# A change to a kernel

A Trainium2 kernel in raw Bass. Each change is traced through the code before it is run; then its result is given, and at the end why.

## The inputs

The reference program's inputs, by name, type and shape:

~~~text
x: float32 [16, 256, 128]
ctx_1024: float32 [16, 64, 128]
L0_xattn_Wq: float32 [128, 128]
L0_xattn_bq: float32 [128]
L0_xattn_Wk: float32 [128, 128]
L0_xattn_bk: float32 [128]
L0_xattn_Wv: float32 [128, 128]
L0_xattn_bv: float32 [128]
L0_xattn_Wo: float32 [128, 128]
L0_xattn_bo: float32 [128]
L0_ffn_Wr: float32 [128, 8]
L0_ffn_br: float32 [8]
L0_ffn_W1: float32 [8, 128, 512]
L0_ffn_b1: float32 [8, 512]
L0_ffn_W2: float32 [8, 512, 128]
L0_ffn_b2: float32 [8, 128]
~~~

## The kernel

This version passes the check below. Parts that the changes do not touch are left out, as marked.

~~~python
import numpy as np
import concourse.bass as bass
from concourse import mybir
from contextlib import ExitStack
F32 = mybir.dt.float32
F32R = mybir.dt.float32r
U32 = mybir.dt.uint32
ALU = mybir.AluOpType
ACT = mybir.ActivationFunctionType
AX_X = mybir.AxisListType.X
P = 128
HEADS = 16
HG = 4
GROUPS = HEADS // HG
PARTS = 3
EPS = 1e-5
_WIDTHS = [("ident", P), ("wq_t", P), ("wk_t", P), ("wv_t", P), ("wo_t", P), ("bv_row", P), ("bo_row", P),
           ("wr", 8), ("br_row", 8), ("bq_col", 1), ("bk_col", 1), ("k_mask", HG), ("v_mask", 64), ("head_sel", HEADS)]
COL = {}
_at = 0
for _name, _w in _WIDTHS:
    COL[_name] = (_at, _at + _w)
    _at += _w
CONST_W = _at
def xattn_moe_kernel(nc, x, ctx_t, consts, experts, out):
    B, TOK, D = x.shape
    KEYS = ctx_t.shape[2] // 2
    QT = TOK // P
    HD = D // HEADS
    FC = 4
    F = FC * P
    NE = experts.shape[0]
    GR = HG * HD
    SR = PARTS * GR
    MR = SR + HEADS
    GK = HG * KEYS
    PAIRS = HEADS // 2
    SCALE = 1.0 / float(np.sqrt(np.float32(HD)))
    assert D == P and QT == 2 and 2 * KEYS == P and SR == 96
    with ExitStack() as ctx:
        def sb(name, shape, dt=F32):
            return ctx.enter_context(nc.sbuf_tensor(name, shape, dt))
        def psum(name, shape):
            return ctx.enter_context(nc.psum_tensor(name, shape, F32))
        def sem(name):
            return ctx.enter_context(nc.semaphore(name))
        cst = sb("cst", [P, CONST_W])
# ... lines 48 to 58 stand in the diff
        ve2 = sb("ve2", [P, 2, QT, 1])
        xn1 = sb("xn1", [P, 2, QT, D])
        xn1_t = sb("xn1_t", [P, TOK])
        q_parts = sb("q_parts", [P, 2, PARTS, TOK], F32R)
        q_stack = sb("q_stack", [P, 2, GROUPS, TOK], F32R)
        k_parts = sb("k_parts", [P, PARTS, B * KEYS], F32R)
# ... lines 65 to 71 stand in the diff
        inv_sum = sb("inv_sum", [P, TOK])
# ... lines 73 to 79 stand in the diff
        route = sb("route", [1, NE])
        route_top = sb("route_top", [1, 8])
        expert_id = sb("expert_id", [1, 2, 8], U32)
        EW = F + FC + F + D
        ew = sb("ew", [P, 2, EW])
        hid_t = sb("hid_t", [P, FC, TOK])
        y_sb = sb("y_sb", [P, 2, QT, D])
        ps_max = [psum(f"ps_max{k}", [P, 512]) for k in range(2)]
        ps_pv = psum("ps_pv", [P, 2, TOK])
        ps_q = psum("ps_q", [P, 2, TOK])
        ps_o = psum("ps_o", [P, 2, TOK])
        ps_ring = [psum(f"ps_ring{k}", [P, 2, TOK]) for k in range(3)]
        def const(name):
            a, b = COL[name]
            return cst[:, a:b]
        def w1_of(par, c):
            return ew[:, par, c * P:(c + 1) * P]
        def b1_of(par, c):
            return ew[:, par, F + c:F + c + 1]
        def w2_of(par, c):
            return ew[:, par, F + FC + c * D:F + FC + (c + 1) * D]
        def b2_of(par):
            return ew[:, par, F + FC + F:EW]
        XLOADS = [0, 1, 4, 10, B]
        x_in = [sem(f"x_in{k}") for k in range(len(XLOADS) - 1)]
        cst_in = sem("cst_in")
        ctx_in = sem("ctx_in")
# ... lines 107 to 113 stand in the diff
        khi_copied = sem("khi_copied")
# ... lines 115 to 125 stand in the diff
        st2_raw = sem("st2_raw")
        st2_done = sem("st2_done")
        xn2_done = sem("xn2_done")
        route_done = sem("route_done")
        top_done = sem("top_done")
# ... lines 131 to 138 stand in the diff
        xn2t_done = sem("xn2t_done")
        k_proj = sem("k_proj")
        v_proj = sem("v_proj")
        tr1_done = sem("tr1_done")
        q_proj = sem("q_proj")
# ... lines 144 to 149 stand in the diff
        logit_done = sem("logit_done")
        up_done = sem("up_done")
# ... lines 152 to 164 stand in the diff
        def pipeline(engine, step, after_step=None):
            def peeled(t):
                step(0, t, lambda k: 0 <= t + k < B, lambda k: t + k)
                if after_step and t in after_step:
                    after_step[t]()
            for t in range(-1, 5):
                peeled(t)
            with engine.Fori(2, B // 2 - 1) as i:
                for j in (1, 2):
                    step(i, j, lambda k: True, lambda k: 4)
            for t in range(B - 1, LAST):
                peeled(t)
        block = ctx.enter_context(nc.Block())
        @block.sync
        def _(sp):
            def load_x(k):
                a, b = XLOADS[k], XLOADS[k + 1]
                sp.dma_start(x_sb[:, a:b], x[a:b].rearrange("b (p q) d -> p b q d", q=QT)).then_inc(x_in[k], 16)
            load_x(0)
            load_x(1)
            load_x(2)
            load_x(3)
            sp.wait_ge(khi_done, 2)
            sp.wait_ge(khi_copied, 4)
            for g in range(GROUPS):
                sp.dma_start(k_stack[:, g, :], k_parts[GR * g:GR * (g + 1)].bitcast(F32)).then_inc(kstack_in, 16)
            def step(i, j, has, age):
# ... lines 192 to 197 stand in the diff
                    for g in range(GROUPS):
                        sp.dma_start(q_stack[0:SR, par, g, :].bitcast(F32),
                                     q_parts[GR * g:GR * (g + 1), par].bitcast(F32)).then_inc(qstack_in[par], 16)
                if has(-1):
                    n, par = 2 * i + j - 1, (j - 1) % 2
                    sp.wait_ge(maxt_done, n + 1)
# ... lines 204 to 221 stand in the diff
            pipeline(sp, step)
            for par in range(2):
                sp.wait_ge(y_out[par], 16 * (B // 2))
        @block.gpsimd
# ... lines 226 to 233 stand in the diff
                pool.wait_ge(ve_done, n + 1)
# ... lines 235 to 242 stand in the diff
                        pool.wait_ge(x1_done, n - 1)
# ... lines 244 to 249 stand in the diff
                        pool.wait_ge(s_done, GROUPS * (n - 1))
                    for g in range(GROUPS):
                        nc.gpsimd.tensor_tensor(
                            k_diag[0:SR, par, g * GK:(g + 1) * GK].rearrange("r (h k) -> r h k", h=HG),
# ... lines 254 to 270 stand in the diff
                pool.wait_ge(kstack_in, 16 * GROUPS)
                for k in range(1, len(x_in)):
                    pool.wait_ge(x_in[k], 16)
            pipeline(pool, step, {-1: rest_loaded})
        @block.scalar
        def _(act):
            act.dma_start(cst[:], consts).then_inc(cst_in, 16)
            act.dma_start(ctx_sb[:], ctx_t.rearrange("b p k -> p b k")).then_inc(ctx_in, 16)
            act.wait_ge(cst_in, 16)
            for c in range(2):
                act.wait_ge(k_proj, c + 1)
                nc.scalar.activation(k_parts[:, 0, c * 512:(c + 1) * 512], ps_max[c][:], ACT.Identity,
                                     bias=const("bk_col")).then_inc(khi_done, 1)
            def exp_group(i, j, g):
                n = 2 * i + j
                act.wait_ge(s_done, GROUPS * n + g + 1)
                nc.scalar.activation(probs_t[:, 2 * g:2 * g + 2, :], ps_ring[(2 + g) % 3][:], ACT.Exp,
                                     scale=SCALE).then_inc(exp_done, 1)
            def step(i, j, has, age):
                if has(0):
                    n, u, par = 2 * i + j, i + j // 2, j % 2
# ... lines 292 to 309 stand in the diff
                        nc.scalar.activation(hid_t[:, c, :], ps_ring[c // 2][:, c % 2, :], ACT.Relu,
                                             bias=b1_of(par, c)).then_inc(hid_done, 1)
                if has(1):
                    n = 2 * i + j + 1
                    act.wait_ge(tr1_done, n + 1)
                    if age(1) >= 1:
                        act.wait_ge(q_proj, n)
                    nc.scalar.copy(xn1_t[:], ps_q[:, 0, :]).then_inc(xn1t_done, 1)
# ... lines 318 to 336 stand in the diff
            ident = const("ident")
            pe.wait_ge(cst_in, 16)
            pe.wait_ge(ctx_in, 16)
            for c in range(2):
                nc.tensor.matmul(ps_max[c][:], const("wk_t"), ctx_sb[:, c * (B // 2):(c + 1) * (B // 2), 0:KEYS],
                                 start=True, stop=True).then_inc(k_proj, 1)
            def project_v():
                for n in range(B):
                    bank = ([ps_o] + ps_ring)[n // 4].rearrange("p a t -> p (a t)")
                    mm = nc.tensor.matmul(bank[:, (n % 4) * D:(n % 4 + 1) * D],
                                          ctx_sb[:, n, :], const("wv_t"), start=True, stop=True)
                    if n % 4 == 3:
                        mm.then_inc(v_proj, 1)
                pe.wait_ge(v_ready, 4)
            def scores_for_max(i, j, q, age):
                n, par = 2 * i + j, j % 2
                for half in range(2):
                    use = 2 * q + half
                    if age >= 1 or use >= 2:
                        pe.wait_ge(max_done, 4 * n + use - 1)
                    for g in (2 * half, 2 * half + 1):
                        mm = nc.tensor.matmul(ps_max[half][:, (g % 2) * GK:(g % 2 + 1) * GK],
                                              q_stack[0:SR, par, g, q * P:(q + 1) * P],
                                              k_diag[0:SR, par, g * GK:(g + 1) * GK], start=True, stop=True)
                    mm.then_inc(smax_done, 1)
            def scores_t(i, j, g, age, ffn_before):
                n, par = 2 * i + j, j % 2
                if g == 0 and age >= 1:
                    pe.wait_ge(exp_done, 4 * n)
                if g in (1, 2):
# ... lines 367 to 373 stand in the diff
                    mm = nc.tensor.matmul(ps_ring[(2 + g) % 3][:, c, :],
                                          k_diag[0:MR, par, (2 * g + c) * P:(2 * g + c + 1) * P],
                                          q_stack[0:MR, par, g, :], start=True, stop=True)
                mm.then_inc(s_done, 1)
# ... lines 378 to 398 stand in the diff
                    pe.wait_ge(qstack_in[par], 16 * GROUPS * (u + 1))
                    pe.wait_ge(kdiag_done, GROUPS * (n + 1))
                    scores_for_max(i, j - 1, 0, age(-1))
                if has(0):
                    n = 2 * i + j
# ... lines 404 to 456 stand in the diff
                    if has(-1):
# ... lines 458 to 494 stand in the diff
            dve.wait_ge(x_in[0], 16)
            dve.wait_ge(cst_in, 16)
            def prepare_k():
                a, b = COL["head_sel"]
                for par in range(2):
                    nc.vector.tensor_copy(
                        k_diag[SR:MR, par, :].rearrange("r (h k) -> r h k", h=HEADS),
                        cst[SR:MR, a:b].unsqueeze(2).to_broadcast([HEADS, HEADS, KEYS])).then_inc(sel_done, 1)
                for c in range(2):
                    cols = slice(c * 512, (c + 1) * 512)
                    dve.wait_ge(khi_done, c + 1)
                    nc.vector.scalar_tensor_tensor(
                        out=k_parts[:, 2, cols], in0=ps_max[c][:], scalar=const("bk_col"),
                        in1=k_parts[:, 0, cols].bitcast(F32), op0=ALU.add, op1=ALU.subtract).then_inc(khi_copied, 1)
                    nc.vector.tensor_copy(k_parts[:, 1, cols], k_parts[:, 0, cols].bitcast(F32)
                                          ).then_inc(khi_copied, 1)
                for k in range(1, len(x_in)):
                    dve.wait_ge(x_in[k], 16)
            def prepare_v():
                for c in range(4):
                    dve.wait_ge(v_proj, c + 1)
                    bank = ([ps_o] + ps_ring)[c]
                    nc.vector.tensor_tensor(v_sb[:, 4 * c:4 * (c + 1), :],
                                            bank.rearrange("p a (b d) -> p (a b) d", d=D),
# ... lines 519 to 533 stand in the diff
                nc.vector.tensor_reduce(negmax[:, par, q, half * 8:(half + 1) * 8],
# ... lines 535 to 554 stand in the diff
                    for q in range(QT):
# ... lines 556 to 589 stand in the diff
                    dve.wait_ge(o_proj, n + 1)
                    dve.wait_ge(xbo_done, n + 1)
                    if age(-2) >= 2:
                        dve.wait_ge(x1b2_done, n - 1)
                        dve.wait_ge(xn2_done, QT * (n - 1))
                    nc.vector.tensor_tensor(x1[:, par], ps_o[:, 0, :].rearrange("p (q d) -> p q d", q=QT),
                                            x_bo[:, par], ALU.add).then_inc(x1_done, 1)
                    dve.wait_ge(x1_done, n + 1)
                    for q in range(QT):
# ... lines 599 to 640 stand in the diff
    import concourse.bacc as _bacc
    from concourse.bass_utils import run_bass_kernel_spmd as _run
    a = {k: np.asarray(v) for k, v in inputs.items()}
    x, ctx = a["x"], a["ctx_1024"]
    B, TOK, D = x.shape
    KEYS = ctx.shape[1]
    W1, W2 = a["L0_ffn_W1"], a["L0_ffn_W2"]
    NE, _, F = W1.shape
    HD = D // HEADS
    f32 = np.float32
    order = np.arange(D).reshape(2, 4, 2, HD).transpose(1, 0, 2, 3).reshape(D)
    parts = {name: np.zeros((P, b - a_), f32) for name, (a_, b) in COL.items()}
    parts["ident"][:] = np.eye(P, dtype=f32)
    parts["wq_t"][:] = a["L0_xattn_Wq"].T
    parts["wk_t"][:] = a["L0_xattn_Wk"].T
    parts["wv_t"][:] = a["L0_xattn_Wv"].T[:, order]
    parts["wo_t"][:] = a["L0_xattn_Wo"].T[order]
    parts["bv_row"][:] = a["L0_xattn_bv"][order][None]
    parts["bo_row"][:] = a["L0_xattn_bo"][None]
    parts["wr"][:] = a["L0_ffn_Wr"]
    parts["br_row"][:] = a["L0_ffn_br"][None]
    parts["bq_col"][:, 0] = a["L0_xattn_bq"]
    parts["bk_col"][:, 0] = a["L0_xattn_bk"]
    rows = np.arange(PARTS * HG * HD)
    parts["k_mask"][rows, rows // (PARTS * HD)] = 1.0
    col = np.arange(64)
    parts["v_mask"][:] = ((col % 32) // 8)[None] == (2 * (col // 32))[None] + (np.arange(P) // KEYS)[:, None]
    parts["head_sel"][rows.size:rows.size + HEADS] = np.eye(HEADS, dtype=f32)
    consts = np.concatenate([parts[name] for name in COL], axis=1)
    experts = np.concatenate([
        W1,
        a["L0_ffn_b1"].reshape(NE, F // P, P).transpose(0, 2, 1),
        W2.reshape(NE, F // P, P, D).transpose(0, 2, 1, 3).reshape(NE, P, F // P * D),
        np.broadcast_to(a["L0_ffn_b2"][:, None, :], (NE, P, D)),
    ], axis=2)
    arrays = {"x": x, "ctx_t": np.concatenate([ctx, ctx], axis=1).transpose(0, 2, 1), "consts": consts, "experts": experts}
    nc = _bacc.Bacc("TRN2", target_bir_lowering=False, num_devices=1)
    in_map, args = {}, []
    for name in _ARGS:
        v = np.ascontiguousarray(arrays[name])
        in_map[f"in_{name}"] = v
        args.append(nc.dram_tensor(f"in_{name}", v.shape, mybir.dt.from_np(v.dtype), kind="ExternalInput").ap())
    args.append(nc.dram_tensor("out_y", x.shape, F32, kind="ExternalOutput").ap())
# ... lines 684 to 686 left out
~~~

## The check

Each version is built for the chip and then run in the instruction-level simulator with its race detector on. The run must end, and the outputs must be finite and agree with the reference within bounds. A version can fail by a data race, a semaphore race, a deadlock, NaN or inf, wrong values, a read of memory that it has not written, or a refusal by the build. The simulator fills memory that was never written with NaN and refuses most reads of bytes that still belong to an earlier tile. The race detector takes semaphore waits and drains, with what follows from them, as order. Queue order serves between TensorE's matmuls and transposes, except in the row-tile case below; on another engine it does not order a compute instruction's write after an earlier compute instruction's read, whatever the distance. It also counts as data races, when nothing orders them, two engines on one PSUM bank and 32-partition quadrant, reads included; two matmuls from different row tiles of one tiling mode into one bank and quadrant; and two Pool instructions in which different Q7 cores both read or both write the same 16 partitions, the cores being counted from each operand's start partition. A wait on an engine's compute instruction covers its earlier compute instructions. Most reads of SBUF or PSUM bytes last written under another tensor's name are refused, padding included.

## Change 1, to the kernel above

~~~diff
--- before.py
+++ after.py
@@ -48,11 +48,14 @@
         ctx_sb = sb("ctx_sb", [P, B, 2 * KEYS])
         x_sb = sb("x_sb", [P, B, QT, D])
         minus_half = sb("minus_half", [P, QT])
+        minus_one = sb("minus_one", [P, QT])
         eps_sb = sb("eps_sb", [P, QT])
         stats1 = sb("stats1", [P, 2, QT, 6])
         mv1 = sb("mv1", [P, 2, QT, 2])
         rstd1 = sb("rstd1", [P, 2, QT, 1])
         ve1 = sb("ve1", [P, 2, QT, 1])
+        nm1 = sb("nm1", [P, 2, QT, 1])
+        shift1 = sb("shift1", [P, 2, QT, 1])
         stats2 = sb("stats2", [P, 2, QT, 6])
         mv2 = sb("mv2", [P, 2, QT, 2])
         rstd2 = sb("rstd2", [P, 2, QT, 1])
@@ -65,7 +68,7 @@
         k_stack = sb("k_stack", [SR, GROUPS, B * KEYS])
         k_diag = sb("k_diag", [P, 2, GROUPS * GK], F32R)
         v_sb = sb("v_sb", [P, B, D])
-        v_diag = sb("v_diag", [P, PAIRS, 32])
+        v_diag = sb("v_diag", [P, 2, PAIRS, 32])
         negmax = sb("negmax", [P, 2, QT, HEADS])
         negmax_t = sb("negmax_t", [HEADS, 2, TOK], F32R)
         probs_t = sb("probs_t", [P, PAIRS, TOK])
@@ -73,7 +76,7 @@
         attn_t = sb("attn_t", [P, TOK])
         x_bo = sb("x_bo", [P, 2, QT, D])
         x1 = sb("x1", [P, 2, QT, D])
-        x1_b2 = sb("x1_b2", [P, 2, QT, D])
+        x1_b2 = sb("x1_b2", [P, QT, D])
         xn2 = sb("xn2", [P, 2, QT, D])
         xn2_t = sb("xn2_t", [P, 2, TOK])
         tok_sum = sb("tok_sum", [P, 2])
@@ -107,7 +110,8 @@
         kstack_in = sem("kstack_in")
         qstack_in = [sem(f"qstack_in{k}") for k in range(2)]
         max_in = [sem(f"max_in{k}") for k in range(2)]
-        expert_in = [sem(f"expert_in{k}") for k in range(2)]
+        up_in = [sem(f"up_in{k}") for k in range(2)]
+        down_in = [sem(f"down_in{k}") for k in range(2)]
         y_out = [sem(f"y_out{k}") for k in range(2)]
         passed = [sem("sp_passed"), sem("dve_passed")]
         sel_done = sem("sel_done")
@@ -115,11 +119,8 @@
         v_ready = sem("v_ready")
         st1_raw = sem("st1_raw")
         st1_done = sem("st1_done")
-        xn1_done = sem("xn1_done")
         max_done = sem("max_done")
-        qhi_copied = sem("qhi_copied")
         q_done = sem("q_done")
-        vdiag_done = sem("vdiag_done")
         inv_done = sem("inv_done")
         attn_done = sem("attn_done")
         x1_done = sem("x1_done")
@@ -131,8 +132,10 @@
         id_done = sem("id_done")
         y_done = sem("y_done")
         khi_done = sem("khi_done")
+        xn1_done = sem("xn1_done")
         xn1t_done = sem("xn1t_done")
         qhi_done = sem("qhi_done")
+        qhi_copied = sem("qhi_copied")
         maxt_done = sem("maxt_done")
         hid_done = sem("hid_done")
         exp_done = sem("exp_done")
@@ -144,6 +147,7 @@
         smax_done = sem("smax_done")
         tmax_done = sem("tmax_done")
         s_done = sem("s_done")
+        sum_done = sem("sum_done")
         pv_done = sem("pv_done")
         o_proj = sem("o_proj")
         tr2_done = sem("tr2_done")
@@ -152,13 +156,16 @@
         down_done = sem("down_done")
         half_set = sem("half_set")
         ve1_done = sem("ve1_done")
+        nm1_done = sem("nm1_done")
         rstd1_done = sem("rstd1_done")
+        shift1_done = sem("shift1_done")
+        vdiag_done = sem("vdiag_done")
         xbo_done = sem("xbo_done")
         kdiag_done = sem("kdiag_done")
         x1b2_done = sem("x1b2_done")
         ve2_done = sem("ve2_done")
         rstd2_done = sem("rstd2_done")
-        LAST = B + 3
+        LAST = B + 4
         def hold(engine, i):
             if not isinstance(i, int):
                 engine.sem_inc(passed[engine is nc.vector], 1)
@@ -192,6 +199,7 @@
                 if has(0):
                     n, u, par = 2 * i + j, i + j // 2, j % 2
                     sp.wait_ge(q_done, n + 1)
+                    sp.wait_ge(qhi_copied, n + 1)
                     hold(sp, i)
                     if age(0) >= 2:
                         sp.wait_ge(s_done, GROUPS * (n - 1))
@@ -204,18 +212,20 @@
                     sp.dma_start(q_stack[SR:MR, par].bitcast(F32),
                                  negmax_t[:, par, :].bitcast(F32).unsqueeze(1).to_broadcast([HEADS, GROUPS, TOK])
                                  ).then_inc(max_in[par], 16)
-                if has(-2):
-                    n, par = 2 * i + j - 2, (j - 2) % 2
-                    if age(-2) >= 2:
+                if has(-3):
+                    n, par = 2 * i + j - 3, (j - 3) % 2
+                    sp.wait_ge(id_done, n + 1)
+                    hold(sp, i)
+                    if age(-3) >= 2:
                         sp.wait_ge(down_done, n - 1)
                         sp.wait_ge(x1b2_done, n - 1)
-                    sp.wait_ge(id_done, n + 1)
-                    hold(sp, i)
+                        hold(sp, i)
                     e = sp.value_load(expert_id[0:1, par, 0:1], min_val=0, max_val=NE - 1)
-                    sp.dma_start(ew[:, par, :], experts[bass.ds(e, 1)].rearrange("o p c -> p (o c)")
-                                 ).then_inc(expert_in[par], 16)
-                if has(-3):
-                    n, par = 2 * i + j - 3, (j - 3) % 2
+                    for a, b, landed in ((0, F + FC, up_in), (F + FC, EW, down_in)):
+                        sp.dma_start(ew[:, par, a:b], experts[bass.ds(e, 1), :, a:b].rearrange("o p c -> p (o c)")
+                                     ).then_inc(landed[par], 16)
+                if has(-4):
+                    n, par = 2 * i + j - 4, (j - 4) % 2
                     sp.wait_ge(y_done, n + 1)
                     sp.dma_start(out[bass.ds(n, 1)].rearrange("b (p q) d -> p (b q d)", q=QT),
                                  y_sb[:, par].rearrange("p q d -> p (q d)")).then_inc(y_out[par], 16)
@@ -226,8 +236,8 @@
         def _(pool):
             nc.gpsimd.memset(minus_half[:], -0.5).then_inc(half_set, 1)
             nc.gpsimd.memset(eps_sb[:], EPS).then_inc(half_set, 1)
-            def rsqrt(i, j, mv, ve, rstd, st_done, ve_done, rstd_done):
-                n, par = 2 * i + j, j % 2
+            nc.gpsimd.memset(minus_one[:], -1.0).then_inc(half_set, 1)
+            def rsqrt(n, par, mv, ve, rstd, st_done, ve_done, rstd_done):
                 pool.wait_ge(st_done, n + 1)
                 nc.gpsimd.tensor_tensor(ve[:, par], mv[:, par, :, 1:2], eps_sb[:].unsqueeze(2), ALU.add
                                         ).then_inc(ve_done, 1)
@@ -235,8 +245,6 @@
                 nc.gpsimd.tensor_tensor(rstd[:, par], ve[:, par], minus_half[:].unsqueeze(2), ALU.pow
                                         ).then_inc(rstd_done, 1)
             def step(i, j, has, age):
-                if has(1):
-                    rsqrt(i, j + 1, mv1, ve1, rstd1, st1_done, ve1_done, rstd1_done)
                 if has(-2):
                     n, par = 2 * i + j - 2, (j - 2) % 2
                     if age(-2) >= 2:
@@ -244,6 +252,25 @@
                     nc.gpsimd.tensor_tensor(x_bo[:, par], x_sb[:, bass.ds(n, 1)].rearrange("p o q d -> p (o q) d"),
                                             const("bo_row").unsqueeze(1).to_broadcast([P, QT, D]), ALU.add
                                             ).then_inc(xbo_done, 1)
+                if has(1):
+                    n, par = 2 * i + j + 1, (j + 1) % 2
+                    rsqrt(n, par, mv1, ve1, rstd1, st1_done, ve1_done, rstd1_done)
+                    nc.gpsimd.tensor_tensor(nm1[:, par], mv1[:, par, :, 0:1], minus_one[:].unsqueeze(2), ALU.mult
+                                            ).then_inc(nm1_done, 1)
+                    pool.wait_ge(rstd1_done, n + 1)
+                    pool.wait_ge(nm1_done, n + 1)
+                    nc.gpsimd.tensor_tensor(shift1[:, par], nm1[:, par], rstd1[:, par], ALU.mult
+                                            ).then_inc(shift1_done, 1)
+                if has(-1):
+                    n, par = 2 * i + j - 1, (j - 1) % 2
+                    pool.wait_ge(v_ready, 4)
+                    if age(-1) >= 2:
+                        pool.wait_ge(pv_done, n - 1)
+                    nc.gpsimd.tensor_tensor(
+                        v_diag[:, par].rearrange("p (a t) c -> p a t c", a=2),
+                        v_sb[:, bass.ds(n, 1), :].rearrange("p o (t c) -> p o t c", c=32).to_broadcast([P, 2, 4, 32]),
+                        const("v_mask").rearrange("p (a c) -> p a c", a=2).unsqueeze(2).to_broadcast([P, 2, 4, 32]),
+                        ALU.mult).then_inc(vdiag_done, 1)
                 if has(0):
                     n, par = 2 * i + j, j % 2
                     if age(0) >= 2:
@@ -254,17 +281,17 @@
                             k_stack[:, g, bass.ds(n * KEYS, KEYS)].unsqueeze(1).to_broadcast([SR, HG, KEYS]),
                             const("k_mask")[0:SR].unsqueeze(2).to_broadcast([SR, HG, KEYS]), ALU.mult
                         ).then_inc(kdiag_done, 1)
-                if has(-3):
-                    n, u, par = 2 * i + j - 3, i + (j - 3) // 2, (j - 3) % 2
-                    pool.wait_ge(expert_in[par], 16 * (u + 1))
-                    if age(-3) >= 2:
-                        pool.wait_ge(y_done, n - 1)
-                    nc.gpsimd.tensor_tensor(x1_b2[:, par], x1[:, par],
+                if has(-4):
+                    n, u, par = 2 * i + j - 4, i + (j - 4) // 2, (j - 4) % 2
+                    pool.wait_ge(down_in[par], 16 * (u + 1))
+                    if age(-4) >= 1:
+                        pool.wait_ge(y_done, n)
+                    nc.gpsimd.tensor_tensor(x1_b2[:], x1[:, par],
                                             b2_of(par).unsqueeze(1).to_broadcast([P, QT, D]), ALU.add
                                             ).then_inc(x1b2_done, 1)
                 if has(-2):
-                    rsqrt(i, j - 2, mv2, ve2, rstd2, st2_done, ve2_done, rstd2_done)
-            pool.wait_ge(half_set, 2)
+                    rsqrt(2 * i + j - 2, (j - 2) % 2, mv2, ve2, rstd2, st2_done, ve2_done, rstd2_done)
+            pool.wait_ge(half_set, 3)
             pool.wait_ge(x_in[0], 16)
             def rest_loaded():
                 pool.wait_ge(cst_in, 16)
@@ -292,18 +319,37 @@
                     act.wait_ge(q_proj, n + 1)
                     if age(0) >= 2:
                         act.wait_ge(qstack_in[par], 16 * GROUPS * u)
-                    nc.scalar.activation(q_parts[:, par, 0, :], ps_q[:, 1, :], ACT.Identity,
-                                         bias=const("bq_col")).then_inc(qhi_done, 1)
+                    for part, done in ((0, qhi_done), (2, qhi_copied)):
+                        nc.scalar.activation(q_parts[:, par, part, :], ps_q[:, 1, :], ACT.Identity,
+                                             bias=const("bq_col")).then_inc(done, 1)
+                if has(-3):
+                    n, par = 2 * i + j - 3, (j - 3) % 2
+                    act.wait_ge(tr2_done, n + 1)
+                    if age(-3) >= 2:
+                        act.wait_ge(up_done, 2 * (n - 1))
+                        act.wait_ge(logit_done, n - 1)
+                    nc.scalar.activation(xn2_t[:, par, :], ps_o[:, 1, :], ACT.Identity,
+                                         accum_out=tok_sum[:, par:par + 1]).then_inc(xn2t_done, 1)
+                if has(1):
+                    n, par = 2 * i + j + 1, (j + 1) % 2
+                    act.wait_ge(shift1_done, n + 1)
+                    if age(1) >= 2:
+                        act.wait_ge(tr1_done, n - 1)
+                    for q in range(QT):
+                        nc.scalar.activation(xn1[:, par, q, :],
+                                             x_sb[:, bass.ds(n, 1), q, :].rearrange("p o d -> p (o d)"),
+                                             ACT.Identity, scale=rstd1[:, par, q, :], bias=shift1[:, par, q, :]
+                                             ).then_inc(xn1_done, 1)
                 if has(-1):
                     n, u, par = 2 * i + j - 1, i + (j - 1) // 2, (j - 1) % 2
                     act.wait_ge(tmax_done, n + 1)
                     if age(-1) >= 2:
                         act.wait_ge(max_in[par], 16 * u)
                     nc.scalar.copy(negmax_t[:, par, :], ps_q[0:HEADS, 1, :]).then_inc(maxt_done, 1)
-                if has(-3):
-                    n, u, par = 2 * i + j - 3, i + (j - 3) // 2, (j - 3) % 2
-                    act.wait_ge(expert_in[par], 16 * (u + 1))
-                    if age(-3) >= 1:
+                if has(-4):
+                    n, u, par = 2 * i + j - 4, i + (j - 4) // 2, (j - 4) % 2
+                    act.wait_ge(up_in[par], 16 * (u + 1))
+                    if age(-4) >= 1:
                         act.wait_ge(down_done, n)
                     for c in range(FC):
                         act.wait_ge(up_done, 2 * n + c // 2 + 1)
@@ -318,19 +364,8 @@
                 if has(-1):
                     if age(-1) >= 1:
                         act.wait_ge(pv_done, 2 * i + j - 1)
-                    exp_group(i, j - 1, 0)
-                    exp_group(i, j - 1, 1)
-                if has(-2):
-                    n, par = 2 * i + j - 2, (j - 2) % 2
-                    act.wait_ge(tr2_done, n + 1)
-                    if age(-2) >= 2:
-                        act.wait_ge(up_done, 2 * (n - 1))
-                        act.wait_ge(logit_done, n - 1)
-                    nc.scalar.activation(xn2_t[:, par, :], ps_o[:, 1, :], ACT.Identity,
-                                         accum_out=tok_sum[:, par:par + 1]).then_inc(xn2t_done, 1)
-                if has(-1):
-                    exp_group(i, j - 1, 2)
-                    exp_group(i, j - 1, 3)
+                    for g in range(GROUPS):
+                        exp_group(i, j - 1, g)
             pipeline(act, step)
         @block.tensor
         def _(pe):
@@ -367,7 +402,7 @@
                     if age >= 1:
                         pe.wait_ge(exp_done, 4 * (n - 1) + g + 1)
                     if ffn_before:
-                        pe.wait_ge(hid_done, 4 * (n - 2) + 2 * g)
+                        pe.wait_ge(hid_done, 4 * (n - 3) + 2 * g)
                 if g == 3:
                     pe.wait_ge(exp_done, 4 * n + 1)
                 for c in range(2):
@@ -378,21 +413,30 @@
             def up(i, j, half, ring_used):
                 n, par = 2 * i + j, j % 2
                 if ring_used:
-                    pe.wait_ge(exp_done, 4 * (n + 1) + half + 2)
+                    pe.wait_ge(exp_done, 4 * (n + 2) + half + 2)
                 for c in (2 * half, 2 * half + 1):
                     mm = nc.tensor.matmul(ps_ring[half][:, c % 2, :], w1_of(par, c), xn2_t[:, par, :],
                                           start=True, stop=True)
                 mm.then_inc(up_done, 1)
-            def down(i, j, half):
+            def down(i, j):
                 n, par = 2 * i + j, j % 2
-                for c in (2 * half, 2 * half + 1):
+                for c in range(FC):
                     pe.wait_ge(hid_done, 4 * n + c + 1)
                     for q in range(QT):
                         mm = nc.tensor.matmul(ps_pv[:, 0, q * P:(q + 1) * P], hid_t[:, c, q * P:(q + 1) * P],
                                               w2_of(par, c), start=(c == 0 and q == 0), stop=(c == FC - 1),
                                               skip_group_check=True)
-                if half == 1:
-                    mm.then_inc(down_done, 1)
+                mm.then_inc(down_done, 1)
+            def heads_product(i, j, bank, part, weights, done):
+                n = 2 * i + j
+                for a in range(2):
+                    pe.wait_ge(exp_done, GROUPS * n + 2 * a + 2)
+                    for tile in range(4):
+                        c = 4 * a + tile
+                        mm = nc.tensor.matmul(bank[32 * tile:32 * (tile + 1), part, :], weights(a, c),
+                                              probs_t[:, c, :], start=(a == 0), stop=(a == 1),
+                                              tile_position=(0, 32 * tile))
+                mm.then_inc(done, 1)
             def step(i, j, has, age):
                 if has(-1):
                     n, u, par = 2 * i + j - 1, i + (j - 1) // 2, (j - 1) % 2
@@ -404,53 +448,60 @@
                     pe.wait_ge(xn1t_done, n + 1)
                     nc.tensor.matmul(ps_q[:, 1, :], const("wq_t"), xn1_t[:], start=True, stop=True
                                      ).then_inc(q_proj, 1)
+                if has(-3):
+                    n, par = 2 * i + j - 3, (j - 3) % 2
+                    pe.wait_ge(xn2_done, QT * (n + 1))
+                    for q in range(QT):
+                        mm = nc.tensor.transpose(ps_o[:, 1, q * P:(q + 1) * P], xn2[:, par, q, :], ident)
+                    mm.then_inc(tr2_done, 1)
+                if has(-2):
+                    if has(0):
+                        pe.wait_ge(q_done, 2 * i + j + 1)
+                        pe.wait_ge(qhi_copied, 2 * i + j + 1)
+                    heads_product(i, j - 2, ps_q, 0,
+                                  lambda a, c: cst[:, COL["v_mask"][0] + 32 * a:COL["v_mask"][0] + 32 * (a + 1)],
+                                  sum_done)
                 if has(-1):
                     scores_for_max(i, j - 1, 1, age(-1))
+                if has(-3):
+                    n, par = 2 * i + j - 3, (j - 3) % 2
+                    pe.wait_ge(xn2t_done, n + 1)
+                    nc.tensor.matmul(ps_o[0:1, 0, 0:NE], tok_sum[:, par:par + 1], const("wr"),
+                                     start=True, stop=True).then_inc(logit_done, 1)
+                if has(-4):
+                    n, u, par = 2 * i + j - 4, i + (j - 4) // 2, (j - 4) % 2
+                    pe.wait_ge(up_in[par], 16 * (u + 1))
+                    up(i, j - 4, 0, has(-2))
                 if has(-2):
-                    n = 2 * i + j - 2
-                    if has(-3):
+                    n, par = 2 * i + j - 2, (j - 2) % 2
+                    if has(-5):
+                        pe.wait_ge(y_done, n - 2)
+                    elif has(-3):
                         pe.wait_ge(attn_done, n)
-                    if has(-4):
-                        pe.wait_ge(y_done, n - 1)
                     pe.wait_ge(vdiag_done, n + 1)
-                    for a in range(2):
-                        pe.wait_ge(exp_done, GROUPS * n + 2 * a + 2)
-                        for part in range(2):
-                            for tile in range(4):
-                                c = 4 * a + tile
-                                m0, m1 = COL["v_mask"][0] + 32 * a, COL["v_mask"][0] + 32 * (a + 1)
-                                weights = v_diag[:, c, :] if part == 0 else cst[:, m0:m1]
-                                mm = nc.tensor.matmul(ps_pv[32 * tile:32 * (tile + 1), part, :], weights,
-                                                      probs_t[:, c, :], start=(a == 0 and part == 0),
-                                                      stop=(a == 1), tile_position=(0, 32 * tile),
-                                                      skip_group_check=True)
-                    mm.then_inc(pv_done, 1)
+                    heads_product(i, j - 2, ps_pv, 0, lambda a, c: v_diag[:, par, c, :], pv_done)
                 if has(-1):
                     n, par = 2 * i + j - 1, (j - 1) % 2
                     pe.wait_ge(max_done, 4 * (n + 1))
-                    if has(0):
+                    if has(-2):
+                        pe.wait_ge(inv_done, n)
+                    elif has(0):
                         pe.wait_ge(q_done, n + 2)
-                    elif age(-1) >= 1:
-                        pe.wait_ge(maxt_done, n)
+                        pe.wait_ge(qhi_copied, n + 2)
                     for q in range(QT):
                         mm = nc.tensor.transpose(ps_q[0:HEADS, 1, q * P:(q + 1) * P], negmax[:, par, q, :], ident)
                     mm.then_inc(tmax_done, 1)
-                if has(-3):
-                    n, u, par = 2 * i + j - 3, i + (j - 3) // 2, (j - 3) % 2
-                    pe.wait_ge(expert_in[par], 16 * (u + 1))
-                    pe.wait_ge(xn2t_done, n + 1)
-                    up(i, j - 3, 0, has(-2))
+                if has(-4):
+                    up(i, j - 4, 1, has(-2))
                 if has(-2):
                     n = 2 * i + j - 2
                     pe.wait_ge(attn_done, n + 1)
-                    if age(-2) >= 1:
+                    if has(-3):
                         pe.wait_ge(route_done, n)
                     for q in range(QT):
                         mm = nc.tensor.matmul(ps_o[:, 0, q * P:(q + 1) * P], attn_t[:, q * P:(q + 1) * P],
                                               const("wo_t"), start=True, stop=True)
                     mm.then_inc(o_proj, 1)
-                if has(-3):
-                    up(i, j - 3, 1, has(-2))
                 if has(1):
                     n, par = 2 * i + j + 1, (j + 1) % 2
                     pe.wait_ge(xn1_done, QT * (n + 1))
@@ -458,37 +509,23 @@
                         pe.wait_ge(maxt_done, n - 1)
                     elif has(0):
                         pe.wait_ge(q_done, n)
+                        pe.wait_ge(qhi_copied, n)
                     for q in range(QT):
                         mm = nc.tensor.transpose(ps_q[:, 0, q * P:(q + 1) * P], xn1[:, par, q, :], ident)
                     mm.then_inc(tr1_done, 1)
-                if has(-3):
-                    n = 2 * i + j - 3
+                if has(-4):
+                    n, u, par = 2 * i + j - 4, i + (j - 4) // 2, (j - 4) % 2
+                    pe.wait_ge(down_in[par], 16 * (u + 1))
                     if has(-2):
-                        pe.wait_ge(attn_done, n + 2)
-                    elif age(-3) >= 1:
+                        pe.wait_ge(attn_done, n + 3)
+                    elif age(-4) >= 1:
                         pe.wait_ge(y_done, n)
-                    down(i, j - 3, 0)
+                    down(i, j - 4)
                 if has(-1):
                     n, u, par = 2 * i + j - 1, i + (j - 1) // 2, (j - 1) % 2
                     pe.wait_ge(max_in[par], 16 * (u + 1))
-                    scores_t(i, j - 1, 0, age(-1), has(-3))
-                    scores_t(i, j - 1, 1, age(-1), has(-3))
-                if has(-2):
-                    n, par = 2 * i + j - 2, (j - 2) % 2
-                    pe.wait_ge(xn2_done, QT * (n + 1))
-                    for q in range(QT):
-                        mm = nc.tensor.transpose(ps_o[:, 1, q * P:(q + 1) * P], xn2[:, par, q, :], ident)
-                    mm.then_inc(tr2_done, 1)
-                if has(-1):
-                    scores_t(i, j - 1, 2, age(-1), has(-3))
-                    scores_t(i, j - 1, 3, age(-1), has(-3))
-                if has(-2):
-                    n, par = 2 * i + j - 2, (j - 2) % 2
-                    pe.wait_ge(xn2t_done, n + 1)
-                    nc.tensor.matmul(ps_o[0:1, 0, 0:NE], tok_sum[:, par:par + 1], const("wr"),
-                                     start=True, stop=True).then_inc(logit_done, 1)
-                if has(-3):
-                    down(i, j - 3, 1)
+                    for g in range(GROUPS):
+                        scores_t(i, j - 1, g, age(-1), has(-4))
             pipeline(pe, step, {0: project_v})
         @block.vector
         def _(dve):
@@ -519,15 +556,6 @@
                                             const("bv_row").unsqueeze(1).to_broadcast([P, 4, D]), ALU.add
                                             ).then_inc(v_ready, 1)
                 dve.wait_ge(v_ready, 4)
-            def spread_v(i, j, age):
-                n = 2 * i + j
-                if age >= 1:
-                    dve.wait_ge(pv_done, n)
-                nc.vector.tensor_tensor(
-                    v_diag[:].rearrange("p (a t) c -> p a t c", a=2),
-                    v_sb[:, bass.ds(n, 1), :].rearrange("p o (t c) -> p o t c", c=32).to_broadcast([P, 2, 4, 32]),
-                    const("v_mask").rearrange("p (a c) -> p a c", a=2).unsqueeze(2).to_broadcast([P, 2, 4, 32]),
-                    ALU.mult).then_inc(vdiag_done, 1)
             def reduce_max(i, j, q, half):
                 n, par = 2 * i + j, j % 2
                 dve.wait_ge(smax_done, 4 * n + 2 * q + half + 1)
@@ -535,20 +563,19 @@
                                         ps_max[half][:].rearrange("p (h k) -> p h k", k=KEYS),
                                         AX_X, ALU.max, negate=True).then_inc(max_done, 1)
             def step(i, j, has, age):
-                if has(1):
-                    n, par = 2 * i + j + 1, (j + 1) % 2
-                    for q in range(QT):
-                        st = nc.vector.bn_stats(stats1[:, par, q, :],
-                                                x_sb[:, bass.ds(n, 1), q, :].rearrange("p o d -> p (o d)"))
-                    st.then_inc(st1_raw, 1)
                 if has(-1):
                     if age(-1) >= 2:
                         dve.wait_ge(tmax_done, 2 * i + j - 2)
                     reduce_max(i, j - 1, 0, 0)
                 if has(1):
+                    n, par = 2 * i + j + 1, (j + 1) % 2
+                    for q in range(QT):
+                        st = nc.vector.bn_stats(stats1[:, par, q, :],
+                                                x_sb[:, bass.ds(n, 1), q, :].rearrange("p o d -> p (o d)"))
+                    st.then_inc(st1_raw, 1)
                     dve.wait_ge(st1_raw, n + 1)
                     if age(1) >= 2:
-                        dve.wait_ge(xn1_done, QT * (n - 1))
+                        dve.wait_ge(shift1_done, n - 1)
                 if has(-1):
                     reduce_max(i, j - 1, 0, 1)
                 if has(1):
@@ -556,34 +583,43 @@
                         st = nc.vector.bn_aggr(mv1[:, par, q, :], stats1[:, par, q, :])
                     st.then_inc(st1_done, 1)
                 if has(0):
-                    n0, par0 = 2 * i + j, j % 2
+                    n0, u0, par0 = 2 * i + j, i + j // 2, j % 2
                     dve.wait_ge(qhi_done, n0 + 1)
+                    if age(0) >= 2:
+                        dve.wait_ge(qstack_in[par0], 16 * GROUPS * u0)
                     nc.vector.scalar_tensor_tensor(
                         out=q_parts[:, par0, 1, :], in0=ps_q[:, 1, :], scalar=const("bq_col"),
                         in1=q_parts[:, par0, 0, :].bitcast(F32), op0=ALU.add, op1=ALU.subtract
-                    ).then_inc(qhi_copied, 1)
-                    nc.vector.tensor_copy(q_parts[:, par0, 2, :], q_parts[:, par0, 0, :].bitcast(F32)
-                                          ).then_inc(q_done, 1)
+                    ).then_inc(q_done, 1)
                 if has(-1):
                     reduce_max(i, j - 1, 1, 0)
                     reduce_max(i, j - 1, 1, 1)
-                if has(1):
-                    dve.wait_ge(rstd1_done, n + 1)
-                    if age(1) >= 2:
-                        dve.wait_ge(tr1_done, n - 1)
-                    for q in range(QT):
-                        nc.vector.tensor_scalar(xn1[:, par, q, :],
-                                                x_sb[:, bass.ds(n, 1), q, :].rearrange("p o d -> p (o d)"),
-                                                mv1[:, par, q, 0:1], rstd1[:, par, q, :],
-                                                ALU.subtract, ALU.mult).then_inc(xn1_done, 1)
+                if has(-3):
+                    n, u, par = 2 * i + j - 3, i + (j - 3) // 2, (j - 3) % 2
+                    dve.wait_ge(logit_done, n + 1)
+                    if age(-3) >= 1:
+                        dve.wait_ge(id_done, n)
+                    if age(-3) >= 2:
+                        dve.wait_ge(up_in[par], 16 * u)
+                    nc.vector.scalar_tensor_tensor(out=route[:], in0=ps_o[0:1, 0, 0:NE], scalar=1.0 / TOK,
+                                                   in1=const("br_row")[0:1], op0=ALU.mult, op1=ALU.add
+                                                   ).then_inc(route_done, 1)
+                    dve.wait_ge(route_done, n + 1)
+                    hold(dve, i)
+                    nc.vector.max(route_top[:], route[:]).then_inc(top_done, 1)
+                    dve.wait_ge(top_done, n + 1)
+                    hold(dve, i)
+                    nc.vector.max_index(expert_id[:, par, :], route_top[:], route[:]).then_inc(id_done, 1)
                 if has(-2):
-                    n, par = 2 * i + j - 2, (j - 2) % 2
+                    n = 2 * i + j - 2
+                    dve.wait_ge(sum_done, n + 1)
+                    if age(-2) >= 1:
+                        dve.wait_ge(attn_done, n)
+                    nc.vector.reciprocal(inv_sum[:], ps_q[:, 0, :]).then_inc(inv_done, 1)
+                    dve.wait_ge(inv_done, n + 1)
                     dve.wait_ge(pv_done, n + 1)
                     if age(-2) >= 1:
-                        dve.wait_ge(attn_done, n)
                         dve.wait_ge(o_proj, n)
-                    nc.vector.reciprocal(inv_sum[:], ps_pv[:, 1, :]).then_inc(inv_done, 1)
-                    dve.wait_ge(inv_done, n + 1)
                     nc.vector.tensor_tensor(attn_t[:], ps_pv[:, 0, :], inv_sum[:], ALU.mult).then_inc(attn_done, 1)
                 if has(-2):
                     n, par = 2 * i + j - 2, (j - 2) % 2
@@ -599,42 +635,25 @@
                         st = nc.vector.bn_stats(stats2[:, par, q, :], x1[:, par, q, :])
                     st.then_inc(st2_raw, 1)
                     dve.wait_ge(st2_raw, n + 1)
-                if has(-1):
-                    spread_v(i, j - 1, age(-1))
-                if has(-2):
+                    hold(dve, i)
                     for q in range(QT):
                         st = nc.vector.bn_aggr(mv2[:, par, q, :], stats2[:, par, q, :])
                     st.then_inc(st2_done, 1)
+                if has(-4):
+                    n4, u, par4 = 2 * i + j - 4, i + (j - 4) // 2, (j - 4) % 2
+                    dve.wait_ge(down_done, n4 + 1)
+                    dve.wait_ge(x1b2_done, n4 + 1)
+                    if age(-4) >= 1:
+                        dve.wait_ge(y_out[1 - par4], 16 * (i + (j - 5) // 2 + 1))
+                    nc.vector.tensor_tensor(y_sb[:, par4], ps_pv[:, 0, :].rearrange("p (q d) -> p q d", q=QT),
+                                            x1_b2[:], ALU.add).then_inc(y_done, 1)
+                if has(-2):
                     dve.wait_ge(rstd2_done, n + 1)
                     if age(-2) >= 2:
                         dve.wait_ge(tr2_done, n - 1)
                     for q in range(QT):
                         nc.vector.tensor_scalar(xn2[:, par, q, :], x1[:, par, q, :], mv2[:, par, q, 0:1],
                                                 rstd2[:, par, q, :], ALU.subtract, ALU.mult).then_inc(xn2_done, 1)
-                if has(-2):
-                    n, u, par = 2 * i + j - 2, i + (j - 2) // 2, (j - 2) % 2
-                    dve.wait_ge(logit_done, n + 1)
-                    if age(-2) >= 1:
-                        dve.wait_ge(id_done, n)
-                    if age(-2) >= 2:
-                        dve.wait_ge(expert_in[par], 16 * u)
-                    nc.vector.scalar_tensor_tensor(out=route[:], in0=ps_o[0:1, 0, 0:NE], scalar=1.0 / TOK,
-                                                   in1=const("br_row")[0:1], op0=ALU.mult, op1=ALU.add
-                                                   ).then_inc(route_done, 1)
-                    dve.wait_ge(route_done, n + 1)
-                    hold(dve, i)
-                    nc.vector.max(route_top[:], route[:]).then_inc(top_done, 1)
-                    dve.wait_ge(top_done, n + 1)
-                    hold(dve, i)
-                    nc.vector.max_index(expert_id[:, par, :], route_top[:], route[:]).then_inc(id_done, 1)
-                if has(-3):
-                    n, u, par = 2 * i + j - 3, i + (j - 3) // 2, (j - 3) % 2
-                    dve.wait_ge(down_done, n + 1)
-                    dve.wait_ge(x1b2_done, n + 1)
-                    if age(-3) >= 2:
-                        dve.wait_ge(y_out[par], 16 * u)
-                    nc.vector.tensor_tensor(y_sb[:, par], ps_pv[:, 0, :].rearrange("p (q d) -> p q d", q=QT),
-                                            x1_b2[:, par], ALU.add).then_inc(y_done, 1)
             pipeline(dve, step, {-1: prepare_k, 0: prepare_v})
 _ARGS = ["x", "ctx_t", "consts", "experts"]
 def kernel(**inputs):
~~~

### Trace

1. The hunks, in order.
 - Buffers: adds `minus_one`, `nm1`, `shift1`; `v_diag` gains a parity dimension; `x1_b2` loses its own.
 - Semaphores: `expert_in` splits into `up_in`/`down_in`; `sum_done`, `nm1_done`, `shift1_done` are added; `LAST` becomes `B + 4`.
 - SP: `q_parts` DMA also waits `qhi_copied`; the expert load moves to stage -3 in two column ranges; the output moves to stage -4.
 - Pool: takes `nm1`, `shift1` and `v_diag`; `x1_b2` moves to stage -4.
 - ACT: writes `q_parts` parts 0 and 2 from `ps_q[:, 1, :]`; takes `xn1` and moves `xn2_t`.
 - PE: softmax sums move to `ps_q[:, 0, :]`; the FFN moves one stage later.
 - DVE: loses `spread_v`, `xn1` and the `tensor_copy` of part 2; route moves to stage -3 and y to -4.

2. Loop bounds. Peeled trips are t = -1..4, the loop covers t = 5..B-2, then t = B-1..B+3. Stage -4 at B+3 handles item B-1, so every item finishes. Inside the loop `age` always answers 4. At t = 5, `y_out[1 - par4]` gets i=2, j=1: par4 = 1, target 16*(2-2+1) = 16 on `y_out[0]`, which is item 0's output. That is right.

3. Does y wait on the wrong parity? Item n waits for item n-1's output. `y_sb[:, par4]` was last sent for item n-2, and DMA completion is not FIFO, as the Trainium skill's DMA page warns. But item n-1's own y already waited for item n-2's full count on this same DVE, so the reuse is ordered.

4. Is single `x1_b2` overwritten early? Pool has `pool.wait_ge(y_done, n)`, so item n-1's read is finished. `x1[:, par]` is rewritten behind `dve.wait_ge(x1b2_done, n - 1)`, which counts item n-2. `ew[:, par]` is reloaded after `down_done` and `x1b2_done` of n-2; `down_done` follows the up matmuls, and through `hid_done` the ACT bias reads too. These close.

5. The `xn1_done` wait on DVE became `dve.wait_ge(shift1_done, n - 1)`. Can Pool overwrite `rstd1[:, par]` or `shift1[:, par]` while ACT still reads item n-2's? With n = t+1, item t-1's `xn1` runs on ACT in step t-2. In step t-1 DVE waits `qhi_done` for item t-1, a later ACT instruction, before reaching the aggregation of step t and its `st1_done`. Pool waits that. For n = 2 the same holds through item 0. Ordered. `nm1` and `ve1` are protected by the `shift1_done` wait itself. `stats1` is rewritten only after that `qhi_done` chain has covered the earlier `st1_done`.

6. New operands: `minus_one` is written by Pool's memset, and `pool.wait_ge(half_set, 3)` precedes its reads. Pool's `v_diag` reads `v_sb` after `v_ready` reaches 4 and `v_mask` after `rest_loaded` has waited `cst_in`. All are SBUF, so GpSimd touches no PSUM. `v_diag[:, par]` reuse waits `pv_done` n-1, which is item n-2. ACT's scale and bias are [P, 1] pointers.

7. PE's use of the `ps_q` bank at t = 2: q projection of item 2, both ACT and DVE reads waited through `q_done` 3 and `qhi_copied` 3, sums for item 0, `inv_done` 1, the max transpose of item 1, `maxt_done` 2, transpose of item 3, `xn1t_done`. The PE writes are each held behind the readers. At t = B, without a `has(0)` wait, the sums need `exp_done` of B-2, which follows that item's negmax copy. So PE against readers is fine.

8. But what orders the two readers of `ps_q` against each other? ACT now runs
`for part, done in ((0, qhi_done), (2, qhi_copied))`, and each activation reads `ps_q[:, 1, :]` on all 128 partitions.
DVE has `dve.wait_ge(qhi_done, n0 + 1)`, then `scalar_tensor_tensor(... in0=ps_q[:, 1, :] ...)`.
Trip t = 0: PE raises `q_proj` to 1. ACT's first activation completes and `qhi_done` becomes 1. ACT's second activation, already permitted by `q_proj`, reads `ps_q`. DVE's wait is met at the same point and it reads `ps_q` as well. `ps_q` is 2*256*4 = 2048 bytes, one bank, so both reads are in the same bank and the same four quadrants.

9. Could another wait separate them? DVE's added wait is `qstack_in[par0]` at `16 * GROUPS * u0`, which concerns item n0-2. DVE never waits `qhi_copied` for item n0 before its read. ACT's second activation waits nothing from `q_done`. SP and PE wait `qhi_copied`, but both act after the two reads. In a middle trip, t = 7, DVE waits `qhi_done` 8 and ACT issues the second activation for item 7, again with no edge. The removed arrangement had only one ACT read, finished before DVE started, and the part 2 copy came from SBUF. The Trainium skill's PSUM page says ScalarE and VectorE reads of one bank and quadrant collide, read against read included, and the check counts this. The finding stands.

10. Remaining banks. `ps_pv`: PV waits `y_done` n-2 or `attn_done` n; down waits `attn_done` n+3 or `y_done` n, and y follows attention in DVE order. `ps_o`: tr2 waits `xn2_done`, logits wait `xn2t_done`, projection waits `route_done`. Ring: up waits `exp_done` 4*(n+2)+half+2; scores wait `hid_done` 4*(n-3)+2*g, with n-3 = t-4. In the drain, down has already waited all four `hid_done` counts before the next up. These hold.

11. Deadlock walk for step t: PE's tr1 needs Pool's `shift1`, which needs DVE's early aggregation; down needs ACT's hid, which needs both ups, and these precede o_proj. DVE's y follows attention and x1 and needs only down and Pool's x1_b2, which precedes Pool's second rsqrt. SP's expert load needs ids from DVE's middle and `down_done` of t-5. No cycle appears.

12. Softmax sums use four column tiles, all row tile 0, each with its own quadrant and start flag, so no row-tile conflict arises. The printed lines do not show the treatment of the dropped `skip_group_check`, but each quadrant holds one open group.

13. Weighing: the unordered ACT and DVE reads of `ps_q` occur from item 0 on every trip, with no edge on any schedule. Nothing found precedes them as a build refusal or deadlock. The forecast is a data race of the PSUM bank kind, between the `qhi_copied` activation and DVE's low-part subtraction.

Verdict before the run: it fails with a data race (chance of passing: 4 in 100).

### Result

The version failed with a data race.

~~~text
PsumBankConflict: PSUM bank conflict (core 0): DVE READ(ps_q) and the earlier Activation READ(ps_q) both use PSUM bank 3, partitions 0-31, and nothing orders them: the earlier instruction is Activation instruction #9 and engine DVE is only synchronized with Activation instructions through #8.
Prior Instruction I-687 : ACT Activation out=[dt.float32r@q_parts_set+512:[[1536, 128], [1, 256]]] in=[dt.float32@ps_q_set+256:[[512, 128], [1, 256]], dt.float32@cst_set+912:[[998, 128], [1, 1]], 1, 0] func=ActivationFunctionType.Identity  update:S[qhi_copied]++1
Current Instruction I-1920 : DVE TensorScalarPtr wait:S[qhi_done]>=1 out=[dt.float32r@q_parts_set+256:[[1536, 128], [1, 256]]] in=[dt.float32@ps_q_set+256:[[512, 128], [1, 256]], dt.float32@cst_set+912:[[998, 128], [1, 1]], dt.float32@q_parts_set:[[1536, 128], [1, 256]]] op0=AluOpType.add reverse0=False op1=AluOpType.subtract reverse1=False apply_transpose=False is_tensor_scalar_addr=False is_scalar_tensor_tensor=True is_tensor_tensor_scan=False negate_second_output=False  update:S[q_done]++1
~~~

## Trying a fix

Steps 8 and 9 found this fault: Activation #9 (I-687) is the part 2 activation that raises `qhi_copied`. `S[qhi_done]>=1` synchronizes DVE's I-1920 only through #8. Both read `ps_q`, bank 3. DVE must wait for `qhi_copied` of the same item.

~~~diff
--- before.py
+++ after.py
@@ -586,4 +586,5 @@
                     n0, u0, par0 = 2 * i + j, i + j // 2, j % 2
                     dve.wait_ge(qhi_done, n0 + 1)
+                    dve.wait_ge(qhi_copied, n0 + 1)
                     if age(0) >= 2:
                         dve.wait_ge(qstack_in[par0], 16 * GROUPS * u0)
~~~

`qhi_copied` rises once per item, so `n0 + 1` makes both ACT reads finish before DVE reads `ps_q`, on every trip. ACT's second activation waits for nothing from this item's `q_done`, so no cycle arises. The same bank's `inv_done`, `maxt_done` and `xn1t_done` chains separate the other readers. The remaining risk is a second fault hidden behind the first, in the left-out lines or in the dropped `skip_group_check`; a pass is much likelier. Chance of passing: 87 in 100.

The patched version passed the check.

The run confirms the cure in the check; the patched version was not run on a chip. The patch gives up only the overlap of DVE's subtraction with ACT's second read, which was the fault. The waits on `qhi_done` in DVE and on `qhi_copied` in SP and PE now follow from other waits and could go.

## Why change 1 failed

The deciding rule is that two engines may not use one PSUM bank and quadrant unordered, reads included. The check states it, and the Trainium skill's PSUM page gives measured collisions on trn2 between ScalarE and VectorE reads. Before the change, ACT read the projection once per item, `qhi_done` ordered DVE's read behind it, and DVE made part 2 from SBUF. On a chip the result would be at risk wherever the two reads overlap.

The trace in hindsight. The forecast was right. Steps 8 and 9 decided it.

Step 11 is false in "needs only down and Pool's x1_b2": y also waits `y_out[1 - par4]` when `age(-4) >= 1`, as step 3 itself discusses. That wait adds no cycle, since it counts the previous item's output.

Step 13 is false in "on every trip": stage 0 runs for t = 0 to B-1, so trips -1 and B to B+3 hold no such pair.

Step 12 leaves the treatment of the dropped `skip_group_check` open. The patched version leaves that call alone and passed, which settles that doubt for the check.

To carry over. When a copy moves to another engine and its source becomes PSUM instead of SBUF, list every read and write of that bank and quadrant and find, for each pair on different engines, a wait or a chain of waits that orders them. A semaphore raised by the first of two reads does not cover the second.
